# A change to a kernel

A Trainium2 kernel in raw Bass for eight cores. Each change is traced through the code before it is run; then its result is given, and at the end why.

## The inputs

From the reference program:

~~~python
kernel_name = 'mk_prb_d1_jaxref_2048_597602'
def setup_inputs(seed: int = 0):
    np.random.seed(seed)
    _w = jnp.asarray
    def _L0_attn_setup():
        import jax, jax.numpy as jnp
        import numpy as np
        HIDDEN = 2048
        NUM_HEADS = 16
        HEAD_DIM = HIDDEN // NUM_HEADS
        RANK = 64
        BATCH = 1
        SEQ = 2048
        key = jax.random.key(seed)
        k1, k2, k3, k4, k5 = jax.random.split(key, 5)
        s_in = 0.02
        return {'hidden_states': jax.random.normal(k1, (BATCH, SEQ, HIDDEN), jnp.float32), 'Wq': jax.random.normal(k2, (RANK, HIDDEN), jnp.float32) * s_in, 'Wk': jax.random.normal(k3, (RANK, HIDDEN), jnp.float32) * s_in, 'Wv': jax.random.normal(k4, (HIDDEN, HIDDEN), jnp.float32) * s_in, 'Wo': jax.random.normal(k5, (HIDDEN, HIDDEN), jnp.float32) * s_in}
    _L0_attn_in = _L0_attn_setup()
    def _L0_ffn_setup():
        import jax, jax.numpy as jnp
        import numpy as np
        B, S, D, H = (4, 2048, 2048, 8192)
        def fwht(x):
            orig_shape = x.shape
            n = orig_shape[-1]
            x = x.reshape(-1, n)
            h = 1
            while h < n:
                xb = x.reshape(-1, n // (2 * h), 2, h)
                a = xb[:, :, 0, :]
                b = xb[:, :, 1, :]
                x = jnp.stack([a + b, a - b], axis=2).reshape(-1, n)
                h *= 2
            scale = jnp.asarray(1.0 / np.sqrt(n), dtype=x.dtype)
            return (x * scale).reshape(orig_shape)
        key = jax.random.key(seed)
        kx, k1, k2, k3 = jax.random.split(key, 4)
        x = jax.random.normal(kx, (B, S, D), dtype=jnp.float32)
        W1 = jax.random.normal(k1, (H, D), dtype=jnp.float32) * (1.0 / np.sqrt(D))
        W2 = jax.random.normal(k2, (D, H), dtype=jnp.float32) * (1.0 / np.sqrt(H))
        W3 = jax.random.normal(k3, (H, D), dtype=jnp.float32) * (1.0 / np.sqrt(D))
        return {'x': x, 'W1': W1, 'W2': W2, 'W3': W3}
    _L0_ffn_in = _L0_ffn_setup()
    _d = {
        "L0_attn_hidden_states": _L0_attn_in["hidden_states"],
        "L0_attn_Wq": _L0_attn_in["Wq"],
        "L0_attn_Wk": _L0_attn_in["Wk"],
        "L0_attn_Wv": _L0_attn_in["Wv"],
        "L0_attn_Wo": _L0_attn_in["Wo"],
        "L0_ffn_W1": _L0_ffn_in["W1"],
        "L0_ffn_W2": _L0_ffn_in["W2"],
        "L0_ffn_W3": _L0_ffn_in["W3"],
    }
    _x0 = _d["L0_attn_hidden_states"]
    _d["L0_attn_hidden_states"] = jax.random.normal(jax.random.fold_in(jax.random.key(seed), 1), (8, 2048, 2048), dtype=_x0.dtype)
    del _x0
    return _d
~~~

## The kernel

This version passes the check below. Parts that the changes do not touch are left out, as marked.

~~~python
import contextlib
import numpy as np
import ml_dtypes
import concourse.bass as bass
import concourse.mybir as mybir
from concourse.bass_utils import run_bass_kernel_spmd
F32 = mybir.dt.float32
BF16 = mybir.dt.bfloat16
AXX = mybir.AxisListType.X
AF = mybir.ActivationFunctionType
ALU = mybir.AluOpType
BF = ml_dtypes.bfloat16
EPS = 1e-5
KB = 1024
T, D, H, R = 2048, 2048, 8192, 64
DT, TT, HT = D // 128, T // 128, H // 128
NP = HT // 2
NU = 4 * NP
XO = [j + 8 * e for j in range(8) for e in range(2)]
POS = (2, 3, 1, 5, 4, 6, 7)
BANK = (0, 1, 2, 3, 0, 1, 3)
XBLK = {2: 0, 3: 1, 4: 2, 5: 3, 1: 4, 6: 5, 7: 6}
WRAW = {3: 0, 4: 3}
WSUM = {1: 0, 2: 1, 5: 2, 6: 3, 7: 4}
ABLK = {1: 5, 2: 4, 3: 0, 4: 1, 5: 6, 6: 2, 7: 3}
ATTBLK = {1: 5, 2: 4, 3: 0, 4: 3, 5: 6, 6: 2, 7: 1}
BBLK = {1: 2, 2: 0, 3: 5, 4: 6, 5: 1, 6: 4, 7: 3}
DPOS = (3, 5, 2, 4, 1, 6, 7)
DADD = {3: ((1, 1), (3, 1)), 5: ((1, 1), (0, -1)), 2: ((2, 1), (3, -1)), 4: ((2, 1), (0, 1)),
        1: ((0, 1), (3, 1)), 6: ((3, 1),), 7: ((0, -1),)}
DLAST = {5: 1, 4: 2, 6: 3, 7: 0}
DGRP = (4, 0, 1, 2, 3)
NGRP = 2 * 7 * 5
RING = 6
PAIR = (3, 1, 2, 0)
F1_UNITS, F2_UNITS = (2, 61), (64, 124)
def _hadamard(n):
    h = np.array([[1.0]], dtype=np.float64)
    while h.shape[0] < n:
        h = np.block([[h, h], [h, -h]])
    return h
def plan_first_stage():
    place, second, tenants, n = {}, {}, [0] * 4, 0
    def take(key, bufs):
        nonlocal n
        place[key] = (n, bufs[0], tenants[bufs[0]])
        second[key] = tenants[bufs[-1]]
        for b in bufs:
            tenants[b] += 1
        n += 1
    for dt in range(4):
        take(("wvo", 0, dt), [dt])
    rot = 0
    def turn(key):
        nonlocal rot
        take(key, [rot % 4])
        rot += 1
    for dt in range(4, DT):
        turn(("wvo", 0, dt))
        if dt >= 6:
            turn(("xt", dt - 6))
    for i in range(10, TT):
        turn(("xt", i))
        if i >= 11:
            turn(("u", 0, i - 11))
    turn(("qk", 0))
    turn(("qk", 1))
    for i in range(TT):
        take(("sc", i), [0, 1])
        take(("u", 0, i + 5) if i < 11 else ("wvo", 1, i - 7), [2 + i % 2])
    rot = 0
    for dt in range(9, DT):
        turn(("wvo", 1, dt))
    for dt in range(4):
        turn(("wvo", 1, dt))
    for i in range(TT):
        turn(("u", 1, i))
    return place, second, tenants, n
def plan_fold():
    at = [[[] for _ in range(7)] for _ in range(NU)]
    for first, (u0, u1) in ((0, F1_UNITS), (256, F2_UNITS)):
        for i in range(256):
            u, pos = divmod(i * 7 * (u1 - u0) // 256, 7)
            at[u0 + u][pos].append(first + i)
    return at
def build_program():
    nc = bass.Bass("TRN2", target_bir_lowering=False, dynamic_dma_scratch_size=1024)
    x = nc.dram_tensor("x", [T, D], F32, kind="ExternalInput").ap()
    wqk = nc.dram_tensor("wqk", [128, DT * 128], F32, kind="ExternalInput").ap()
    wo = nc.dram_tensor("wo", [2, DT, 128, 1024], F32, kind="ExternalInput").ap()
    wva = nc.dram_tensor("wva", [DT, 128, 512], F32, kind="ExternalInput").ap()
    wvb_ = nc.dram_tensor("wvb_", [DT - 4, 128, DT * 128], F32, kind="ExternalInput").ap()
    w1 = nc.dram_tensor("w1", [NP, 128, 4096], F32, kind="ExternalInput").ap()
    w3 = nc.dram_tensor("w3", [NP, 128, 4096], F32, kind="ExternalInput").ap()
    w2 = nc.dram_tensor("w2", [2 * HT, 128, 1024], F32, kind="ExternalInput").ap()
    h128c = nc.dram_tensor("h128", [128, 128], BF16, kind="ExternalInput").ap()
    h64c = nc.dram_tensor("h64", [128, 64], BF16, kind="ExternalInput").ap()
    idc = nc.dram_tensor("identc", [128, 128], BF16, kind="ExternalInput").ap()
    fconst = nc.dram_tensor("fconst", [128, 2], F32, kind="ExternalInput").ap()
    out = nc.dram_tensor("out", [T, D], F32, kind="ExternalOutput").ap()
    s_t1 = nc.dram_tensor("s_t1", [2 * HT, 2, 64, 2, 512], BF16, kind="Internal").ap()
    s_as = nc.dram_tensor("s_as", [7, 1024, 1024], BF16, kind="Internal").ap()
    s_hs = nc.dram_tensor("s_hs", [7, 2, 128, NP, 512], BF16, kind="Internal").ap()
    s_ws = nc.dram_tensor("s_ws", [7, 128, NP + 8, 1024], BF16, kind="Internal").ap()
    t1_rows = s_t1.rearrange("(h a) c t e x -> a c (t e) h x", h=2)
    as_rows = s_as.rearrange("i p j -> p i j")
    hs_rows = s_hs.rearrange("i s p k t -> s k p i t")
    ws_rows = s_ws.rearrange("i p k d -> k p i d")
    place, second, s1_tenants, s1_tiles = plan_first_stage()
    fold_at = plan_fold()
    stack = contextlib.ExitStack()
    def sem(name):
        return stack.enter_context(nc.semaphore(name))
    const_in, wqk_in = sem("const_in"), sem("wqk_in")
    wo_in = [sem(f"wo_in{i}") for i in range(4)]
    wva_in = [sem(f"wva_in{i}") for i in range(8)]
    wv_in = [sem(f"wv_in{i}") for i in range(2)]
    x_in = [sem(f"x_in{i}") for i in range(3)]
    wo_cast, wva_cast, wv_cast, wva_done = sem("wo_cast"), sem("wva_cast"), sem("wv_cast"), sem("wva_done")
    ln_stats, ln_mean, ln_sd, ln_rstd, ln_bias, ln_norm = (
        sem("ln_stats"), sem("ln_mean"), sem("ln_sd"), sem("ln_rstd"), sem("ln_bias"), sem("ln_norm"))
    s1_full = sem("s1_full")
    s1_free = [sem(f"s1_free{b}") for b in range(4)]
    negm_done, sum_done, recip_done, a_done, as_done = (
        sem("negm_done"), sem("sum_done"), sem("recip_done"), sem("a_done"), sem("as_done"))
    a_out = [sem("a_out0"), sem("a_out1")]
    us_done = sem("us_done")
    u_out = [sem("u_out0"), sem("u_out1")]
    xs_done = sem("xs_done")
    raw_in = [sem(f"raw_in{i}") for i in range(4)]
    wsum = sem("wsum")
    up_full, rcopy, comb, silu_done, hsum = (
        sem("up_full"), sem("rcopy"), sem("comb"), sem("silu_done"), sem("hsum"))
    hid_out = [sem("hid_out0"), sem("hid_out1")]
    w2_in = [sem(f"w2_in{i}") for i in range(8)]
    fold_full, ev1, ev2, fsum = (
        sem("fold_full"), sem("ev1"), sem("ev2"), sem("fsum"))
    t1_out = [sem(f"t1_out{i}") for i in range(4)]
    t1_in = [sem(f"t1_in{i}") for i in range(3)]
    ws_out = [sem("ws_out0"), sem("ws_out1")]
    da_in = [sem(f"da_in{i}") for i in range(RING)]
    db_in = [sem(f"db_in{i}") for i in range(RING)]
    grp_done, pair_full, acc_add = sem("grp_done"), sem("pair_full"), sem("acc_add")
    xr_in = [sem(f"xr_in{i}") for i in range(4)]
    o_out = [sem(f"o_out{i}") for i in range(4)]
    def sbuf(name, w, dt):
        return stack.enter_context(nc.sbuf_tensor(name, [128, w], dt))
    ident = sbuf("ident", 128, BF16)
    cH = sbuf("cH", 128, BF16)
    cH64 = sbuf("cH64", 64, BF16)
    fcb = sbuf("fcb", 2, F32)
    stat6 = sbuf("stat6", 2 * 24, F32)
    mv = sbuf("mv", 4, F32)
    sd = sbuf("sd", 2, F32)
    rstd = sbuf("rstd", 2, F32)
    nbias = sbuf("nbias", 2, F32)
    negm = sbuf("negm", 2, F32)
    asum = sbuf("asum", 4, F32)
    atot = sbuf("atot", 2, F32)
    arcp = sbuf("arcp", 2, F32)
    ps = stack.enter_context(nc.psum_tensor("ps", [128, 4096], F32))
    def at(name, kb, w, dt):
        return nc.alloc_sbuf_tensor_at(name, [128, w], dt, offset=3 * KB + kb * KB)
    xq = at("xq", 0, 7 * 8192, BF16)
    wob = at("wob", 64, DT * 1024, BF16)
    wof = at("wof", 96, 4 * 1024, F32)
    wvf = at("wvf", 112, 2 * 2048, F32)
    wvb = at("wvb", 128, 2 * 2048, BF16)
    wvo = [at("wvo_lo", 136, 8 * 1024, BF16), at("wvo_hi", 200, 8 * 1024, BF16)]
    xbuf = at("xbuf", 152, 3 * D, F32)
    xnbuf = at("xnbuf", 176, 2 * D, BF16)
    wqkb = at("wqkb", 216, DT * 128, BF16)
    qf = at("qf", 152, T, BF16)
    kf = at("kf", 156, T, BF16)
    abuf = at("abuf", 160, 4 * T, BF16)
    asb = at("asb", 176, 3 * 1024, BF16)
    usb = at("usb", 184, 16 * 512, BF16)
    raw = [at(f"raw{i}", kb, 4 * 1024, BF16) for i, kb in enumerate((112, 120, 128, 172))]
    sil = at("sil", 136, 4 * 512, F32)
    lin = at("lin", 144, 2 * 512, F32)
    rbuf = at("rbuf", 148, 2 * 512, F32)
    wset = [at("wset0", 152, 5 * 1024, BF16), at("wset1", 162, 5 * 1024, BF16)]
    hid = at("hid", 180, 16 * 512, BF16)
    w2b = at("w2b", 196, 8 * 1024, BF16)
    t1ev = at("t1ev", 212, 4 * 1024, BF16)
    t1b = at("t1b", 196, 3 * 1024, BF16)
    wsb = at("wsb", 202, 2 * 9 * 512, BF16)
# ... lines 188 to 192 left out
    def cols(t, k, w):
        return t[:, k * w:(k + 1) * w]
    def buf(b):
        return ps[:, b * 1024:(b + 1) * 1024]
    def bank(b):
        return ps[:, b * 512:(b + 1) * 512]
    def blocks(t, w=512):
        return t[:].rearrange("p (s x) -> p s x", x=w)
    def full(key):
        return place[key][0] + 1
    def nslot(total, ring, s):
        return len(range(s, total, ring))
    def wvo_at(dt):
        return wvo[dt // 8][:, (dt % 8) * 1024:(dt % 8 + 1) * 1024]
    def folds(u):
        return [f for of in fold_at[u] for f in of] if 0 <= u < NU else []
# ... lines 209 to 214 left out
    for i in range(TT):
        _, b, before = place["xt", i]
        xt_freed[b] = max(xt_freed.get(b, 0), before + 1)
    def ubank(u, pos):
        return (4 * u + BANK[pos]) % 6
    GATE = {"t": 1, "c12": 2, "w": 3, "c22": 4, "c11": 5}
    LIN = {"t": 1, "c12": 2, "h12": 3, "w": 4, "h21": 5, "c22": 6, "h22": 7, "c11": 8, "h11": 9}
    def step(u, what):
        return (u // 2) * 14 + (5 + LIN[what] if u % 2 else GATE[what])
    def up(u, pos):
        return 7 * u + pos + 1
    def last_unit(p, m):
        return 4 * (p - 1) + 2 + m
    def adds(n, tt):
        k, of = divmod(n, 7)
        whole = sum(len(DADD[i]) for i in DPOS)
        return 4 * (k * whole + sum(len(DADD[i]) for i in DPOS[:of])) + (tt + 1) * len(DADD[DPOS[of]])
    with nc.Block() as block:
        @block.sync
        def _(eng):
            def load_wo(hf, k):
                n = hf * DT + k
                if n >= 4:
                    eng.wait_ge(wo_cast, n - 3)
                eng.dma_start(out=cols(wof, n % 4, 1024), in_=wo[hf, k]).then_inc(wo_in[n % 4], 16)
            def load_wv(n):
                hf, i = divmod(n, 12) if n < 24 else (1, n - 24 + 12)
                if n == 0:
                    eng.wait_ge(wva_cast, 12)
                if n == 1:
                    eng.wait_ge(wva_cast, 16)
                if n >= 2:
                    eng.wait_ge(wv_cast, n - 1)
                src = wvb_[i] if i < 12 else wva[(i - 12) * 4:(i - 11) * 4].rearrange("k p c -> p k c")
                eng.dma_start(out=cols(wvf, n % 2, 2048), in_=src).then_inc(wv_in[n % 2], 16)
            def load_x(i):
                if i >= 3:
                    eng.wait_ge(ln_norm, i - 2)
                t = XO[i]
                eng.dma_start(out=cols(xbuf, i % 3, D), in_=x[t * 128:(t + 1) * 128, :]).then_inc(x_in[i % 3], 16)
# ... lines 255 to 280 left out
            def load_t1(n):
                if n == 0:
                    eng.wait_ge(fold_full, 512)
                    for s in range(4):
                        eng.wait_ge(t1_out[s], 16 * 32)
                if n >= 3:
                    eng.wait_ge(fold_full, 512 + 2 * (n - 3) + 2)
                a, c = (n // 4) + NP * (n % 2), (n // 2) % 2
                eng.dma_start(out=cols(t1b, n % 3, 1024).rearrange("p (h x) -> p h x", h=2),
                              in_=t1_rows[a, c]).then_inc(t1_in[n % 3], 16)
            def store_hid(g):
                p, q = divmod(g, 2)
                eng.wait_ge(hsum, 3 * (g + 1))
                eng.dma_start(out=hs_rows[q, p], in_=blocks(hid)[:, 1 + 7 * q:8 + 7 * q, :]).then_inc(hid_out[q], 16)
            def load_group(n):
# ... lines 296 to 319 left out
                else:
                    for j in range(8):
                        eng.dma_start(out=cols(da[slot], j, 512),
                                      in_=s_as[ATTBLK[m], s * 512:(s + 1) * 512, j * 128:(j + 1) * 128],
                                      transpose=True).then_inc(da_in[slot], 16)
            for u in range(NU):
                if u == NU - 2:
# ... lines 327 to 343 left out
        def _(eng):
            def cast_wo(hf, k):
                n = hf * DT + k
                if hf == 1 and k == 0:
                    eng.wait_ge(s1_full, full(("wvo", 0, DT - 1)))
                eng.wait_ge(wo_in[n % 4], 16 * (n // 4 + 1))
                eng.tensor_copy(out=cols(wob, k, 1024), in_=cols(wof, n % 4, 1024)).then_inc(wo_cast, 1)
            def cast_wv(n):
                eng.wait_ge(wv_in[n % 2], 16 * (n // 2 + 1))
                if n == 0:
                    eng.wait_ge(wva_done, 12)
                if n == 1:
                    eng.wait_ge(s1_full, full(("wvo", 0, 3)))
                if 2 <= n < 26:
                    eng.wait_ge(s1_full, full(("wvo", (n - 2) // 12, 4 + (n - 2) % 12)))
                if n >= 26:
                    eng.wait_ge(wva_done, 15 + n - 25)
                eng.tensor_copy(out=cols(wvb, n % 2, 2048), in_=cols(wvf, n % 2, 2048)).then_inc(wv_cast, 1)
# ... lines 362 to 371 left out
            def load_raw(n):
                if n == 0:
                    eng.wait_ge(wv_cast, 28)
                    eng.wait_ge(s1_full, full(("wvo", 1, 3)))
                if n == 3:
                    eng.wait_ge(as_done, 5 * 8)
                    for b in range(2):
                        eng.wait_ge(a_out[b], 32 * 4)
                if n >= 4:
                    eng.wait_ge(up_full, up(last_unit((n - 4) // 2 + 1, n % 2), 4))
                eng.dma_start(out=raw[n % 4][:], in_=(w1, w3)[n % 2][n // 2]).then_inc(raw_in[n % 4], 16)
            def load_w2(n):
                if n == 0:
                    eng.wait_ge(s1_full, s1_tiles)
                    for b in range(2):
                        eng.wait_ge(u_out[b], 16 * 8)
                if n >= 8:
                    eng.wait_ge(fold_full, 4 * (n - 8) + 4)
                eng.dma_start(out=cols(w2b, n % 8, 1024), in_=w2[n]).then_inc(w2_in[n % 8], 16)
# ... lines 391 to 418 left out
        def _(eng):
# ... lines 420 to 428 left out
                eng.bn_aggr(out=mv[:, b * 2:b * 2 + 2], in_=stat6[:, b * 24:(b + 1) * 24]).then_inc(ln_mean, 1)
                eng.wait_ge(ln_sd, i + 1)
                eng.reciprocal(out=rstd[:, b:b + 1], in_=sd[:, b:b + 1]).then_inc(ln_rstd, 1)
                eng.wait_ge(ln_rstd, i + 1)
                eng.wait_ge(ln_mean, i + 1)
                eng.scalar_tensor_tensor(out=nbias[:, b:b + 1], in0=mv[:, b * 2:b * 2 + 1], scalar=-1.0,
                                         in1=rstd[:, b:b + 1], op0=ALU.mult, op1=ALU.mult).then_inc(ln_bias, 1)
            def evict_wvo(hf, dt):
                n, b, _ = place["wvo", hf, dt]
                eng.wait_ge(s1_full, n + 1)
                eng.tensor_copy(out=wvo_at(dt), in_=buf(b)).then_inc(s1_free[b], 1)
            evict_wvo(0, 0)
            evict_wvo(0, 2)
            for i in range(12):
                layernorm(i)
                evict_wvo(0, 4 + i)
            for i in range(12, TT):
                layernorm(i)
            def u_sums(hf, j):
                n, b, before = place["u", hf, 2 * j + 1]
                g = hf * 8 + j
                base = 1 + 7 * (g % 2)
                eng.wait_ge(s1_free[b], before + 1)
                n, b, before = place["u", hf, 2 * j]
                eng.wait_ge(s1_free[b], before + 1)
                right_sums(blocks(usb), base, 0, 15, us_done)
            def right_sums(v, base, b12, b21, done):
                eng.tensor_tensor(out=v[:, base + 2:base + 4, :], in0=v[:, base:b21 + 1:b21 - base, :],
                                  in1=v[:, base + 1:base + 2, :].to_broadcast([128, 2, 512]),
                                  op=ALU.add).then_inc(done, 1)
                eng.tensor_tensor(out=v[:, base + 4, :], in0=v[:, base, :], in1=v[:, b12, :],
                                  op=ALU.add).then_inc(done, 1)
                eng.tensor_tensor(out=v[:, base + 5, :], in0=v[:, b12, :], in1=v[:, base + 1, :],
                                  op=ALU.subtract).then_inc(done, 1)
                eng.tensor_tensor(out=v[:, base + 6, :], in0=v[:, b21, :], in1=v[:, base, :],
                                  op=ALU.subtract).then_inc(done, 1)
            def softmax_end(i):
                e = i % 2
                eng.wait_ge(s1_free[1], second["sc", i] + 1)
                eng.wait_ge(s1_free[0], place["sc", i][2] + 1)
                eng.tensor_tensor(out=atot[:, e:e + 1], in0=asum[:, 2 * e:2 * e + 1], in1=asum[:, 2 * e + 1:2 * e + 2],
                                  op=ALU.add).then_inc(sum_done, 1)
                eng.wait_ge(sum_done, i + 1)
                eng.reciprocal(out=arcp[:, e:e + 1], in_=atot[:, e:e + 1]).then_inc(recip_done, 1)
                eng.wait_ge(recip_done, i + 1)
                rows = cols(abuf, i % 4, T)
                eng.tensor_scalar(out=rows, in0=rows, scalar1=arcp[:, e:e + 1],
                                  scalar2=None, op0=ALU.mult).then_inc(a_done, 1)
            def a_sums(j):
                v, o = blocks(abuf, 1024)[:, 4 * (j % 2):4 * (j % 2) + 4, :], blocks(asb, 1024)
                eng.wait_ge(a_done, 2 * j + 2)
                if j >= 1:
                    eng.wait_ge(a_out[(j - 1) % 2], 32 * ((j - 1) // 2 + 1))
                eng.tensor_tensor(out=o[:, 0, :], in0=v[:, 2, :], in1=v[:, 3, :], op=ALU.add).then_inc(as_done, 1)
                eng.tensor_tensor(out=o[:, 1, :], in0=v[:, 0, :], in1=v[:, 3, :], op=ALU.add).then_inc(as_done, 1)
                eng.tensor_tensor(out=o[:, 2, :], in0=v[:, 0, :], in1=v[:, 1, :], op=ALU.add).then_inc(as_done, 1)
                eng.wait_ge(as_done, 5 * j + 3)
                eng.tensor_tensor(out=v[:, 1, :], in0=v[:, 3, :], in1=v[:, 1, :], op=ALU.subtract).then_inc(as_done, 1)
                eng.tensor_tensor(out=v[:, 2, :], in0=v[:, 2, :], in1=v[:, 0, :], op=ALU.subtract).then_inc(as_done, 1)
            u_sums(0, 0)
            u_sums(0, 1)
            for i in range(TT):
                eng.wait_ge(s1_full, full(("sc", i)))
                eng.reduce_max(out=negm[:, i % 2:i % 2 + 1], in_=ps[:, 0:T], axis=AXX,
                               negate=True).then_inc(negm_done, 1)
                if i >= 1:
                    softmax_end(i - 1)
                if i >= 1 and i % 2 == 0:
                    a_sums(i // 2 - 1)
                if i in (1, 3, 5, 7, 9, 11):
                    u_sums(0, 2 + (i - 1) // 2)
                if i in (12, 14):
                    evict_wvo(1, i - 8)
            softmax_end(TT - 1)
            a_sums(7)
            for dt in range(8, DT, 2):
                evict_wvo(1, dt)
            evict_wvo(1, 0)
            evict_wvo(1, 2)
            def xquarter(i, d):
                return xq[:, i * 8192 + d * 1024:i * 8192 + (d + 2) * 1024]
            eng.wait_ge(s1_full, full(("wvo", 1, 3)))
            for b, before in xt_freed.items():
                eng.wait_ge(s1_free[b], before)
            for dst, p0, p1 in ((4, 0, 3), (5, 0, 1), (6, 2, 3)):
                for d in range(0, 8, 2):
                    eng.tensor_tensor(out=xquarter(dst, d), in0=xquarter(p0, d), in1=xquarter(p1, d),
                                      op=ALU.add).then_inc(xs_done, 1)
            xcol = xq[:].rearrange("p (i d t) -> p i d t", i=7, d=8)
            def w_sums(s, part):
                p, m = divmod(s, 2)
                v, o = blocks(raw[s % 4], 1024), blocks(wset[m], 1024)
                if p >= 1:
                    eng.wait_ge(up_full, up(last_unit(p, m), (2, 3, 6)[part]))
                if part == 0:
                    eng.wait_ge(raw_in[s % 4], 16 * (s // 4 + 1))
                    eng.tensor_tensor(out=o[:, 0:2, :], in0=v[:, 0:3:2, :],
                                      in1=v[:, 3:4, :].to_broadcast([128, 2, 1024]), op=ALU.add).then_inc(wsum, 1)
                if part == 1:
                    eng.tensor_tensor(out=o[:, 2, :], in0=v[:, 0, :], in1=v[:, 1, :], op=ALU.add).then_inc(wsum, 1)
                if part == 2:
                    eng.tensor_tensor(out=o[:, 3:5, :], in0=v[:, 2:4, :], in1=v[:, 0:2, :],
                                      op=ALU.subtract).then_inc(wsum, 1)
            for j in range(8):
                if j == 5:
                    for b in range(2):
                        eng.wait_ge(a_out[b], 32 * 4)
                    for s in range(2):
                        for part in range(3):
                            w_sums(s, part)
                u_sums(1, j)
                eng.wait_ge(s1_full, full(("u", 1, 2 * j + 1)))
                if j == 0:
                    eng.wait_ge(xs_done, 12)
                t = slice(j * 128, (j + 1) * 128)
                eng.tensor_tensor(out=xcol[:, 1, :, t], in0=xcol[:, 1, :, t], in1=xcol[:, 3, :, t],
                                  op=ALU.subtract).then_inc(xs_done, 1)
                eng.tensor_tensor(out=xcol[:, 2, :, t], in0=xcol[:, 2, :, t], in1=xcol[:, 0, :, t],
                                  op=ALU.subtract).then_inc(xs_done, 1)
            def fold_sums(n):
                eng.wait_ge(ev2, 4 * n + 4)
                right_sums(blocks(wsb), 9 * (n % 2) + 1, 9 * (n % 2), 9 * (n % 2) + 8, fsum)
            summed = 0
            def due(u, pos):
                nonlocal summed
                if u % 4 == 3 and u + 1 < NU:
                    w_sums(2 * (u // 4 + 1), pos // 2)
                if u % 4 == 0 and 4 <= u < NU:
                    w_sums(2 * (u // 4) + 1, pos // 2)
                while summed < 2 * NP and quad_end[summed] < 7 * u + pos:
                    fold_sums(summed)
                    summed += 1
# ... lines 561 to 629 left out
            for n in range(14):
                m = DPOS[n % 7]
                for tt in range(4):
# ... lines 633 to 638 left out
                    for qd, sign in DADD[m]:
                        dst = acc[qd * 4 + tt]
                        eng.tensor_tensor(out=dst[:], in0=dst[:], in1=buf(PAIR[tt]),
                                          op=ALU.add if sign > 0 else ALU.subtract).then_inc(acc_add, 1)
        @block.scalar
        def _(eng):
            for k in range(DT):
                eng.wait_ge(wva_in[k % 8], 16 * (k // 8 + 1))
                if k >= 8:
                    eng.wait_ge(wva_done, k - 7)
                eng.activation(out=cols(wvb, k % 8, 512), in_=cols(wvf, k % 8, 512), func=AF.Copy).then_inc(wva_cast, 1)
            def evict_wvo(hf, dt):
                n, b, _ = place["wvo", hf, dt]
                eng.wait_ge(s1_full, n + 1)
                eng.activation(out=wvo_at(dt), in_=buf(b), func=AF.Copy).then_inc(s1_free[b], 1)
            def evict_xt(i):
                n, b, _ = place["xt", i]
                th, c = divmod(XO[i], 8)
                eng.wait_ge(s1_full, n + 1)
                eng.activation(out=xq[:, 0:32768].rearrange("p (dh th d t) -> p dh th d t", dh=2, th=2, d=8)[
                                   :, :, th, :, c * 128:(c + 1) * 128],
                               in_=buf(b).bitcast(BF16).rearrange("p (dh d t) -> p dh d t", dh=2, d=8),
                               func=AF.Copy).then_inc(s1_free[b], 1)
            def evict_u(hf, i):
                n, b, before = place["u", hf, i]
                j, e = divmod(i, 2)
                g = hf * 8 + j
                base = 1 + 7 * (g % 2)
                v = blocks(usb)
                eng.wait_ge(s1_full, n + 1)
                if g >= 1:
                    eng.wait_ge(us_done, 4 * g)
                if g >= 2:
                    eng.wait_ge(u_out[g % 2], 16 * (g // 2))
                dst = v[:, base + 1:16:14 - base, :] if e else v[:, 0:base + 1:base, :]
                eng.activation(out=dst, in_=buf(b).rearrange("p (s x) -> p s x", x=512),
                               func=AF.Copy).then_inc(s1_free[b], 1)
            def store_u(hf, j):
                g = hf * 8 + j
                eng.wait_ge(us_done, 4 * g + 4)
                eng.dma_start(out=ws_rows[NP + j, :, :, hf * 512:(hf + 1) * 512],
                              in_=blocks(usb)[:, 1 + 7 * (g % 2):8 + 7 * (g % 2), :]).then_inc(u_out[g % 2], 16)
            evict_wvo(0, 1)
            evict_wvo(0, 3)
            eng.wait_ge(const_in, 64)
            for i in range(TT):
                b = i % 2
                eng.wait_ge(ln_mean, i + 1)
                eng.activation(out=sd[:, b:b + 1], in_=mv[:, b * 2 + 1:b * 2 + 2], func=AF.Sqrt,
                               bias=fcb[:, 0:1]).then_inc(ln_sd, 1)
                eng.wait_ge(ln_bias, i + 1)
                if i >= 2:
                    eng.wait_ge(s1_full, full(("xt", i - 2)))
                eng.activation(out=cols(xnbuf, b, D), in_=cols(xbuf, i % 3, D), func=AF.Identity,
                               scale=rstd[:, b:b + 1], bias=nbias[:, b:b + 1]).then_inc(ln_norm, 1)
                if i >= 2:
                    evict_xt(i - 2)
                if i >= 13:
                    evict_u(0, i - 13)
            evict_xt(TT - 2)
            evict_u(0, 3)
            store_u(0, 0)
            evict_xt(TT - 1)
            evict_u(0, 4)
            store_u(0, 1)
            for w in range(2):
                n, b, _ = place["qk", w]
                eng.wait_ge(s1_full, n + 1)
                eng.activation(out=qf[0:R, w * 1024:(w + 1) * 1024], in_=buf(b)[0:R, :], func=AF.Copy)
                eng.activation(out=kf[0:R, w * 1024:(w + 1) * 1024], in_=buf(b)[R:2 * R, :],
                               func=AF.Copy).then_inc(s1_free[b], 1)
            def store_a(j):
                eng.wait_ge(as_done, 5 * j + 5)
                r = slice(j * 128, (j + 1) * 128)
                eng.dma_start(out=as_rows[r, 0:4, :], in_=blocks(abuf, 1024)[:, 4 * (j % 2):4 * (j % 2) + 4, :]
                              ).then_inc(a_out[j % 2], 16)
                eng.dma_start(out=as_rows[r, 4:7, :], in_=blocks(asb, 1024)).then_inc(a_out[j % 2], 16)
            for i in range(TT):
                j, e = i // 2, i % 2
                if i >= 3 and e == 1:
                    store_a(j - 1)
                eng.wait_ge(negm_done, i + 1)
                if j >= 2:
                    eng.wait_ge(a_out[j % 2], 32 * (j // 2))
                for q in range(2):
                    eng.activation(out=abuf[:, (i % 4) * T + q * 1024:(i % 4) * T + (q + 1) * 1024], in_=buf(q),
                                   func=AF.Exp, bias=negm[:, e:e + 1],
                                   accum_out=asum[:, 2 * e + q:2 * e + q + 1]).then_inc(s1_free[q], 1)
                if i < 11:
                    evict_u(0, i + 5)
                    if i % 2 == 1:
                        store_u(0, 2 + (i - 1) // 2)
                elif i % 2 == 0:
                    evict_wvo(1, i - 7)
            store_u(0, 7)
            store_a(7)
            for dt in range(9, DT, 2):
                evict_wvo(1, dt)
            evict_wvo(1, 1)
            evict_wvo(1, 3)
            for i in range(TT):
                evict_u(1, i)
                if i % 2 == 1 and i >= 3:
                    store_u(1, i // 2 - 1)
            store_u(1, 7)
            def copy_r2(u):
                eng.wait_ge(up_full, up(u, 0))
                if u >= 1:
                    eng.wait_ge(comb, step(u - 1, "c22"))
                eng.activation(out=cols(rbuf, 0, 512), in_=bank(ubank(u, 0)), func=AF.Copy).then_inc(rcopy, 1)
            def copy_r3(u):
                eng.wait_ge(up_full, up(u, 1))
                eng.activation(out=cols(rbuf, 1, 512), in_=bank(ubank(u, 1)), func=AF.Copy).then_inc(rcopy, 1)
            def silu_c21(u):
                eng.wait_ge(comb, step(u, "w"))
                eng.activation(out=cols(sil, 0, 512), in_=bank(ubank(u, 4)), func=AF.Silu).then_inc(silu_done, 1)
            def silu_rest(u):
                eng.wait_ge(comb, step(u, "c11"))
                eng.activation(out=sil[:, 512:2048], in_=sil[:, 512:2048], func=AF.Silu).then_inc(silu_done, 1)
            def fold_evict(f):
                eng.wait_ge(fold_full, 4 * (f // 2) + 4 if f < 256 else f + 257)
                src = bank(6 + f % 2)
                if f < 256:
                    n = f // 2
                    if f % 2 == 0 and n >= 4:
                        eng.wait_ge(t1_out[n % 4], 16 * (n // 4))
                    if f == 0:
                        for b in range(2):
                            eng.wait_ge(u_out[b], 16 * 8)
                    eng.activation(out=t1ev[:, (n % 4) * 1024 + (f % 2) * 512:(n % 4) * 1024 + (f % 2 + 1) * 512],
                                   in_=src, func=AF.Copy).then_inc(ev1, 1)
                else:
                    n, j = divmod(f - 256, 4)
# ... lines 772 to 776 left out
                    if f == 256:
                        for s in range(4):
                            eng.wait_ge(t1_out[s], 16 * 32)
                    eng.activation(out=blocks(wsb)[:, base + (0, 1, 8, 2)[j], :], in_=src, func=AF.Copy,
                                   scale=float(1.0 / np.sqrt(H))).then_inc(ev2, 1)
            def store_t1(n):
                eng.wait_ge(ev1, 2 * n + 2)
                t, c = divmod(n, 2)
                eng.dma_start(out=s_t1[:, c, t].rearrange("p e x -> p (e x)"), in_=cols(t1ev, n % 4, 1024)).then_inc(t1_out[n % 4], 16)
            def store_ws(n):
                p, c = divmod(n, 2)
                eng.wait_ge(fsum, 4 * n + 4)
                eng.dma_start(out=ws_rows[p, :, :, c * 512:(c + 1) * 512],
                              in_=blocks(wsb)[:, 9 * (n % 2) + 1:9 * (n % 2) + 8, :]).then_inc(ws_out[n % 2], 16)
            def fold_evicts(u, pos):
                for f in fold_at[u][pos]:
                    fold_evict(f)
                    if f < 256 and f % 2 == 0 and f >= 2:
                        store_t1(f // 2 - 1)
                    if f == 255:
                        store_t1(127)
                    if f >= 260 and f % 4 == 1:
                        store_ws((f - 256) // 4 - 1)
# ... lines 800 to 826 left out
        def _(eng):
            def take(key):
                n, b, before = place[key]
                if before:
                    eng.wait_ge(s1_free[b], before)
                return b
            def wvo_mm(b, lhs, k, first, last):
                for o in range(2):
                    mm = eng.matmul(ps[:, b * 1024 + o * 512:b * 1024 + (o + 1) * 512], lhs,
                                    wob[:, k * 1024 + o * 512:k * 1024 + (o + 1) * 512], start=first, stop=last)
                return mm
            def do_wvo(hf, dt):
                n = hf * 12 + dt - 4
                eng.wait_ge(wv_cast, n + 1)
                b = take(("wvo", hf, dt))
                for k in range(DT):
                    if hf == 1 and dt == 4:
                        eng.wait_ge(wo_cast, DT + k + 1)
                    mm = wvo_mm(b, wvb[:, (n % 2) * 2048 + k * 128:(n % 2) * 2048 + (k + 1) * 128], k,
                                k == 0, k == DT - 1)
                mm.then_inc(s1_full, 1)
            def do_xt(i):
                eng.wait_ge(ln_norm, i + 1)
                b = take(("xt", i))
                pb = buf(b).bitcast(BF16)
                for d in range(DT):
                    mm = eng.transpose(pb[:, d * 128:(d + 1) * 128],
                                       xnbuf[:, (i % 2) * D + d * 128:(i % 2) * D + (d + 1) * 128], ident[:])
                mm.then_inc(s1_full, 1)
            def xtile(d, t):
                o = ((d // 8) * 2 + t // 8) * 8192 + (d % 8) * 1024 + (t % 8) * 128
                return xq[:, o:o + 128]
            def do_u(hf, i):
                b = take(("u", hf, i))
                for d in range(DT):
                    for o in range(2):
                        mm = eng.matmul(ps[:, b * 1024 + o * 512:b * 1024 + (o + 1) * 512], xtile(d, XO[i]),
                                        wvo_at(d)[:, o * 512:(o + 1) * 512], start=(d == 0), stop=(d == DT - 1))
                mm.then_inc(s1_full, 1)
            for dt in range(4):
                take(("wvo", 0, dt))
            for k in range(DT):
                eng.wait_ge(wva_cast, k + 1)
                eng.wait_ge(wo_cast, k + 1)
                for dt in range(4):
                    mm = wvo_mm(dt, wvb[:, (k % 8) * 512 + dt * 128:(k % 8) * 512 + (dt + 1) * 128], k,
                                k == 0, k == DT - 1)
                    if k == DT - 1:
                        mm.then_inc(s1_full, 1)
                if k < DT - 1:
                    mm.then_inc(wva_done, 1)
            eng.wait_ge(const_in, 64)
            for dt in range(4, DT):
                do_wvo(0, dt)
                if dt >= 6:
                    do_xt(dt - 6)
            def wvo_evicted(hf):
                for dt in range(DT):
                    _, b, before = place["wvo", hf, dt]
                    eng.wait_ge(s1_free[b], before + 1)
            for i in range(10, TT):
                do_xt(i)
                if i == 11:
                    wvo_evicted(0)
                if i >= 11:
                    for e in (i - 11,):
                        _, b, before = place["xt", e]
                        eng.wait_ge(s1_free[b], before + 1)
                    do_u(0, i - 11)
            for b, before in xt_freed.items():
                eng.wait_ge(s1_free[b], before)
            eng.wait_ge(wqk_in, 16)
            for w in range(2):
                b = take(("qk", w))
                for d in range(DT):
                    for o in range(2):
                        c = ((d // 8) * 2 + w) * 8192 + (d % 8) * 1024 + o * 512
                        mm = eng.matmul(ps[:, b * 1024 + o * 512:b * 1024 + (o + 1) * 512], cols(wqkb, d, 128),
                                        xq[:, c:c + 512], start=(d == 0), stop=(d == DT - 1))
                mm.then_inc(s1_full, 1)
            for i in range(TT):
                if i == 0:
                    for w in range(2):
                        _, b, before = place["qk", w]
                        eng.wait_ge(s1_free[b], before + 1)
                before = place["sc", i][2]
                eng.wait_ge(s1_free[0], before)
                eng.wait_ge(s1_free[1], second["sc", i])
                t = XO[i]
                for o in range(4):
                    mm = eng.matmul(ps[:, o * 512:(o + 1) * 512], qf[0:R, t * 128:(t + 1) * 128],
                                    kf[0:R, o * 512:(o + 1) * 512], start=True, stop=True)
                mm.then_inc(s1_full, 1)
                if i < 11:
                    do_u(0, i + 5)
                else:
                    do_wvo(1, i - 7)
            for dt in range(9, DT):
                do_wvo(1, dt)
            for dt in range(4):
                take(("wvo", 1, dt))
            for kq in range(4):
                n = 24 + kq
                eng.wait_ge(wv_cast, n + 1)
                for dt in range(4):
                    for k in range(kq * 4, kq * 4 + 4):
                        c = (n % 2) * 2048 + (k % 4) * 512 + dt * 128
                        mm = wvo_mm(place["wvo", 1, dt][1], wvb[:, c:c + 128], k, k == 0, k == DT - 1)
                    if kq == 3:
                        mm.then_inc(s1_full, 1)
                if kq < 3:
                    mm.then_inc(wva_done, 1)
            wvo_evicted(1)
            for i in range(TT):
                do_u(1, i)
            def do_fold(f):
                if f == 0:
                    eng.wait_ge(s1_free[3], s1_tenants[3])
                if f >= 258:
                    eng.wait_ge(ev2, f - 257)
                elif f >= 256:
                    eng.wait_ge(ev1, f - 1)
                elif f >= 2:
                    eng.wait_ge(ev1, f)
                if f < 256:
                    n = f // 2
                    eng.wait_ge(w2_in[n % 8], 16 * (n // 8 + 1))
                    for h in range(2):
                        for e in range(2):
                            c = (n % 8) * 1024 + h * 512
                            eng.matmul(bank(6 + e)[64 * h:64 * h + 64, :], cH64[64 * e:64 * e + 64, :],
                                       w2b[64 * e:64 * e + 64, c:c + 512], start=True, stop=True,
                                       tile_position=(64 * e, 64 * h)).then_inc(fold_full, 1)
                else:
                    n, j = divmod(f - 256, 4)
                    row, right = ((0, 1), (0, 0), (1, 0), (1, 1))[j]
                    l = 2 * n + row
                    eng.wait_ge(t1_in[l % 3], 16 * (l // 3 + 1))
                    lhs, c = cH, (l % 3) * 1024 + (0 if right else 512)
                    eng.matmul(bank(6 + f % 2), lhs[:], t1b[:, c:c + 512], start=True, stop=True).then_inc(fold_full, 1)
            def product(u, pos):
                p, q, m = u // 4, (u // 2) % 2, u % 2
                s = 2 * p + m
                if q == 0:
                    if pos in (0, 2):
                        eng.wait_ge(wsum, 3 * s + 1)
                    if pos in (1, 4):
                        eng.wait_ge(raw_in[s % 4], 16 * (s // 4 + 1))
                    if pos == 3:
                        eng.wait_ge(wsum, 3 * s + 2)
                    if pos >= 5:
                        eng.wait_ge(wsum, 3 * s + 3)
                if u == 0 and pos == 0:
                    eng.wait_ge(xs_done, 20)
# ... lines 981 to 1008 left out
                for d in range(8):
                    mm = eng.matmul(bank(ubank(u, pos)),
                                    lhs[:, c * 1024 + d * 128:c * 1024 + (d + 1) * 128],
                                    xq[:, XBLK[i] * 8192 + d * 1024 + q * 512:XBLK[i] * 8192 + d * 1024 + (q + 1) * 512],
                                    start=(d == 0 and pos < 4), stop=(d == 7), skip_group_check=True)
                mm.then_inc(up_full, 1)
            for u in range(NU):
                for pos in range(7):
# ... lines 1017 to 1020 left out
            for n in range(NGRP):
# ... lines 1022 to 1025 left out
                for tt in range(4):
# ... lines 1027 to 1033 left out
                    for kk in range(8):
                        for c in range(2):
                            mm = eng.matmul(ps[:, PAIR[tt] * 1024 + c * 512:PAIR[tt] * 1024 + (c + 1) * 512],
                                            da[slot][:, kk * 512 + tt * 128:kk * 512 + (tt + 1) * 128],
                                            db[slot][:, kk * 1024 + c * 512:kk * 1024 + (c + 1) * 512],
                                            start=(i == 0 and kk == 0), stop=(i == 4 and kk == 7))
                    if i == 4:
                        mm.then_inc(pair_full, 1)
                if i < 4:
                    mm.then_inc(grp_done, 1)
    stack.close()
    return nc
def kernel(L0_attn_hidden_states, L0_attn_Wq, L0_attn_Wk, L0_attn_Wv, L0_attn_Wo,
           L0_ffn_W1, L0_ffn_W2, L0_ffn_W3):
    x = np.ascontiguousarray(np.asarray(L0_attn_hidden_states, dtype=np.float32))
    B = x.shape[0]
    nc = build_program()
    def up_pieces(w):
        w = np.asarray(w, np.float32).reshape(2, NP, 128, 2, 8, 128)
        return np.ascontiguousarray(w.transpose(1, 5, 0, 3, 4, 2)).reshape(NP, 128, 4096)
# ... lines 1054 to 1057 left out
    common = {
# ... lines 1059 to 1066 left out
        "h64": np.tile(_hadamard(64), (2, 1)).astype(BF),
        "identc": np.eye(128).astype(BF),
        "fconst": np.tile(np.array([[EPS, 0.0]], np.float32), (128, 1)),
# ... lines 1070 to 1074 left out
~~~

## The check

Each version is built for the chip and then run in the instruction-level simulator with its race detector on. The run must end, and the outputs must be finite and agree with the reference within bounds. A version can fail by a data race, a semaphore race, a deadlock, NaN or inf, wrong values, a read of memory that it has not written, or a refusal by the build. The simulator fills memory that was never written with NaN and refuses most reads of bytes that still belong to an earlier tile.

## Change 1, to the kernel above

~~~diff
--- before.py
+++ after.py
@@ -47,7 +47,7 @@
         second[key] = tenants[bufs[-1]]
         for b in bufs:
             tenants[b] += 1
-        n += 1
+        n += key[0] != "sc"
     for dt in range(4):
         take(("wvo", 0, dt), [dt])
     rot = 0
@@ -123,6 +123,7 @@
     s1_free = [sem(f"s1_free{b}") for b in range(4)]
     negm_done, sum_done, recip_done, a_done, as_done = (
         sem("negm_done"), sem("sum_done"), sem("recip_done"), sem("a_done"), sem("as_done"))
+    q_done, sc_full = sem("q_done"), sem("sc_full")
     a_out = [sem("a_out0"), sem("a_out1")]
     us_done = sem("us_done")
     u_out = [sem("u_out0"), sem("u_out1")]
@@ -487,8 +488,13 @@
                 eng.tensor_tensor(out=v[:, 2, :], in0=v[:, 2, :], in1=v[:, 0, :], op=ALU.subtract).then_inc(as_done, 1)
             u_sums(0, 0)
             u_sums(0, 1)
+            for w in range(2):
+                n, b, _ = place["qk", w]
+                eng.wait_ge(s1_full, n + 1)
+                for r in (0, R):
+                    eng.tensor_copy(out=qf[r:r + R, w * 1024:(w + 1) * 1024], in_=buf(b)[0:R, :]).then_inc(q_done, 1)
             for i in range(TT):
-                eng.wait_ge(s1_full, full(("sc", i)))
+                eng.wait_ge(sc_full, 4 * i + 4)
                 eng.reduce_max(out=negm[:, i % 2:i % 2 + 1], in_=ps[:, 0:T], axis=AXX,
                                negate=True).then_inc(negm_done, 1)
                 if i >= 1:
@@ -704,8 +710,8 @@
             for w in range(2):
                 n, b, _ = place["qk", w]
                 eng.wait_ge(s1_full, n + 1)
-                eng.activation(out=qf[0:R, w * 1024:(w + 1) * 1024], in_=buf(b)[0:R, :], func=AF.Copy)
-                eng.activation(out=kf[0:R, w * 1024:(w + 1) * 1024], in_=buf(b)[R:2 * R, :],
+                eng.activation(out=kf[0:R, w * 1024:(w + 1) * 1024], in_=buf(b)[R:2 * R, :], func=AF.Copy)
+                eng.activation(out=kf[R:2 * R, w * 1024:(w + 1) * 1024], in_=buf(b)[R:2 * R, :],
                                func=AF.Copy).then_inc(s1_free[b], 1)
             def store_a(j):
                 eng.wait_ge(as_done, 5 * j + 5)
@@ -909,14 +915,16 @@
                     for w in range(2):
                         _, b, before = place["qk", w]
                         eng.wait_ge(s1_free[b], before + 1)
+                    eng.wait_ge(q_done, 4)
                 before = place["sc", i][2]
                 eng.wait_ge(s1_free[0], before)
                 eng.wait_ge(s1_free[1], second["sc", i])
                 t = XO[i]
                 for o in range(4):
-                    mm = eng.matmul(ps[:, o * 512:(o + 1) * 512], qf[0:R, t * 128:(t + 1) * 128],
-                                    kf[0:R, o * 512:(o + 1) * 512], start=True, stop=True)
-                mm.then_inc(s1_full, 1)
+                    r = R * (o % 2)
+                    eng.matmul(ps[:, o * 512:(o + 1) * 512], qf[r:r + R, t * 128:(t + 1) * 128],
+                               kf[r:r + R, o * 512:(o + 1) * 512], start=True, stop=True,
+                               tile_position=(r, 0)).then_inc(sc_full, 1)
                 if i < 11:
                     do_u(0, i + 5)
                 else:
~~~

### Trace

1. Hunks in order.
- `n += key[0] != "sc"`: score tiles stop using up an `s1_full` number. `place`, `full()` and `s1_tiles` change.
- Two new semaphores, `q_done` and `sc_full`.
- Vector queue: four `tensor_copy` from the `qk` PSUM buffers into `qf[0:64]` and `qf[64:128]`, each incrementing `q_done`. The `reduce_max` now waits `sc_full >= 4*i+4`.
- Scalar queue: the `qf` copy is gone; `kf[0:64]` and `kf[64:128]` are both filled from `buf(b)[64:128]`, and the second copy increments `s1_free[b]`.
- Tensor queue: wait `q_done >= 4` at i = 0; the four score matmuls alternate row halves with `tile_position=(r, 0)`, and each increments `sc_full`. They no longer touch `s1_full`.

2. Does the renumbering still match the tensor queue's increments? Walk `plan_first_stage`. Four `wvo` tiles take 0..3. Then 12 `wvo` and 10 `xt` come from `dt` 4..15, and 6 `xt` and 5 `u` from i = 10..15, which is 33 turns, so n = 37. `qk 0` gets 37 and `qk 1` gets 38. For i = 0, `("sc", 0)` is stored with n = 39 and leaves n at 39, so `("u", 0, 5)` also gets 39. On the tensor queue, `qk 1` makes `s1_full` 39, the scores add nothing, and `do_u(0, 5)` makes it 40, which is `full(("u", 0, 5))`. Middle trip i = 8: 39+8 = 47 is `u 0 13`, and eight `u` tiles came before it. Last trip i = 15: n = 54 for `wvo 1 8`, again with 15 companions before it. The remaining 7 + 4 + 16 tiles end at 55+27 = 82, so `s1_tiles` = 82. The total of increments is the same: 39+16+27. `load_w2`'s `s1_full >= s1_tiles` can be met.

3. Does any printed line still use the `sc` number? `softmax_end` uses `second["sc", i]` and `place["sc", i][2]`. Those are tenant counts, and the tenants loop is untouched. The tensor queue uses the same two fields. The only printed `full(("sc", i))` was the one replaced. Lines 209 to 214, 362 to 371 and others are unseen, and nothing is assumed about them.

4. Which buffers hold `qk`, and who may overwrite them? The rotation is at 33 and 34, so `qk 0` is in buffer 1 (banks 2, 3) and `qk 1` in buffer 2 (banks 4, 5). Vector reads partitions 0-63, but `s1_free` is incremented only by Scalar. Could a later tile overwrite Vector's source? The next writer of buffer 1 is score 0 and the next of buffer 2 is `do_u(0, 5)`. Both are issued after `eng.wait_ge(q_done, 4)`, and 4 means both copies for both w have completed, because no other line adds to `q_done`. That line closes the write-after-read question.

5. Vector and Scalar may read one bank at the same time. Vector takes `buf(b)[0:R, :]`, quadrants 0 and 1; Scalar takes `buf(b)[R:2 * R, :]`, quadrants 2 and 3. The Trainium skill's PSUM page states that collisions are per bank × 32-partition quadrant, and that different quadrants of one bank run clean. Both accesses only read. A checker that looked at whole banks would be stricter than that, and only this residue is left.

6. Are the new SBUF writes safe against older data? `qf` is at 152..156 and `kf` at 156..160, over `xbuf` slot 0 (152..160). Slot 0 last holds i = 15. Its last reader is the Scalar Identity activation that brings `ln_norm` to 16; `do_xt(15)` waits for 16 and precedes `qk` on the tensor queue; Vector waits `s1_full >= 38`. The chain orders Vector's write after Scalar's read. Vector's own statistics reads feed `ln_mean` and so precede that activation. The upper halves are new partitions of the same range, and the later occupant `wset0` (152..162) is written by Vector at j = 5, after `sc_full >= 64` has been met on the same queue. No overlap is open.

7. Are both halves written before the first read, with the right rows? `qf[r:r + R]` receives `buf(b)[0:R]` for r = 0 and 64, w = 0 and 1, filling 2048 columns. `kf` receives rows 64..127 in both halves. Tensor waits `s1_free` for both `qk` tiles and `q_done >= 4`. The first `kf` activation has no increment of its own; the second, behind it on ScalarE's strict FIFO, carries it. Odd o multiplies Q's copy by K's copy on rows 64..127, and the contraction is still 64 long. Values are unchanged.

8. Operand legality. `tensor_copy` takes fp32 from PSUM at partition 0 and writes bf16 to SBUF at 64; one tensor input, start quadrant aligned. Its output shift of 64 partitions has no rule against it in the skill, which does not state one either way; the held-instruction model treats input and output quadrants separately. For the matmul, the tensor-engine page wants the tile position to match the operands' start partition: lhs and rhs start at r, the output at partition 0, and the position is (r, 0). It matches. Output is 512 fp32, one bank each.

9. Row tiles at once: r = 0 goes to banks 0 and 2, r = 64 to banks 1 and 3. The known danger is two row tiles in one bank at the same time. No bank is shared among the four. The following `do_u` goes to buffers 2 or 3, which are banks 4 to 7. `start=True` clears bits only in its own bank. Nothing to find here.

10. Can `sc_full` be met by other increments? After trip 0 it is 4, and Vector's wait is 4. Trip 1's scores wait `s1_free[0]` and `s1_free[1]`, which Scalar's Exp of trip 0 increments after `negm_done >= 1`, itself after Vector's wait. At i = 8 the wait is 36, at i = 15 it is 64, and the total is 64. No increment runs ahead, and each bank's own matmul is counted.

11. Is there a new cycle? Vector reaches its copies after `u_sums(0, 1)`, which needs `u 0 2` and `u 0 3` evicted. Scalar evicts those before `store_u(0, 1)`, whose `us_done >= 8` comes from that same `u_sums`. Tensor's `qk` needs `xt` evictions and `s1_free`, and nothing from the new copies. Then `q_done` reaches 4 and score 0 starts. The wait graph has no loop.

12. Weighing. Numbering, frees, aliasing, tile positions and counts all close. The riskiest new access is Vector's read of the `qk` buffers outside `s1_free`; `eng.wait_ge(q_done, 4)` closes it. What remains is the simultaneous reading of one bank's different quadrants and the unseen lines. The forecast is a pass.

Verdict before the run: it passes the check (chance of passing: 88 in 100).

### Result

The version passed the check. It also gave the right result on a Trainium2 chip.

## Why change 1 passed

A near version failed with a data race:

~~~text
PsumBankConflict: PSUM bank conflict (core 0): DVE READ(ps) and the earlier Activation READ(ps) both use PSUM bank 2, partitions 0-31, and nothing orders them: the earlier instruction is Activation instruction #74 and engine DVE is only synchronized with Activation instructions through #71.
Prior Instruction I-5977 : ACT Activation out=[dt.bfloat16@qf_53_set:[[2048, 64], [1, 1024]]] in=[dt.float32@ps_set+1024:[[4096, 64], [1, 1024]], 0, 1, 0] func=ActivationFunctionType.Copy 
Current Instruction I-1807 : DVE TensorCopy out=[dt.bfloat16@qf_53_set+131072:[[2048, 64], [1, 1024]]] in=[dt.float32@ps_set+1024:[[4096, 64], [1, 1024]]]  update:S[qk_twice]++1
~~~

From that version to this one:

~~~diff
--- before.py
+++ after.py
@@ -124,5 +124,5 @@
     negm_done, sum_done, recip_done, a_done, as_done = (
         sem("negm_done"), sem("sum_done"), sem("recip_done"), sem("a_done"), sem("as_done"))
-    qk_twice, sc_full = sem("qk_twice"), sem("sc_full")
+    q_done, sc_full = sem("q_done"), sem("sc_full")
     a_out = [sem("a_out0"), sem("a_out1")]
     us_done = sem("us_done")
@@ -492,7 +492,6 @@
                 n, b, _ = place["qk", w]
                 eng.wait_ge(s1_full, n + 1)
-                eng.tensor_copy(out=qf[R:2 * R, w * 1024:(w + 1) * 1024], in_=buf(b)[0:R, :]).then_inc(qk_twice, 1)
-                eng.tensor_copy(out=kf[R:2 * R, w * 1024:(w + 1) * 1024],
-                                in_=buf(b)[R:2 * R, :]).then_inc(qk_twice, 1)
+                for r in (0, R):
+                    eng.tensor_copy(out=qf[r:r + R, w * 1024:(w + 1) * 1024], in_=buf(b)[0:R, :]).then_inc(q_done, 1)
             for i in range(TT):
                 eng.wait_ge(sc_full, 4 * i + 4)
@@ -712,6 +711,6 @@
                 n, b, _ = place["qk", w]
                 eng.wait_ge(s1_full, n + 1)
-                eng.activation(out=qf[0:R, w * 1024:(w + 1) * 1024], in_=buf(b)[0:R, :], func=AF.Copy)
-                eng.activation(out=kf[0:R, w * 1024:(w + 1) * 1024], in_=buf(b)[R:2 * R, :],
+                eng.activation(out=kf[0:R, w * 1024:(w + 1) * 1024], in_=buf(b)[R:2 * R, :], func=AF.Copy)
+                eng.activation(out=kf[R:2 * R, w * 1024:(w + 1) * 1024], in_=buf(b)[R:2 * R, :],
                                func=AF.Copy).then_inc(s1_free[b], 1)
             def store_a(j):
@@ -917,5 +916,5 @@
                         _, b, before = place["qk", w]
                         eng.wait_ge(s1_free[b], before + 1)
-                    eng.wait_ge(qk_twice, 4)
+                    eng.wait_ge(q_done, 4)
                 before = place["sc", i][2]
                 eng.wait_ge(s1_free[0], before)
~~~

The place most likely to break is the pair of engines that start on the same `qk` buffer. Vector and Scalar both wait only for `eng.wait_ge(s1_full, n + 1)`, so nothing orders their reads of `buf(b)`. The kernel holds because the rows are split: Vector's two `tensor_copy` take `in_=buf(b)[0:R, :]`, and both Scalar activations take `buf(b)[R:2 * R, :]`, quadrants 0 and 1 against 2 and 3.

The near version split the work by destination half. Scalar read `buf(b)[0:R, :]` into `qf[0:R]` while Vector read the same rows into `qf[R:2 * R]`. The message names exactly that pair: both read from `ps_set+1024` (buffer 1, where `qk 0` lies) and meet in bank 2, partitions 0-31, with DVE synchronized only through Activation #71 and not #74. The two reads of `buf(b)[R:2 * R, :]` into `kf` are unordered in the same way and likely conflict as well; the message names only the `qf` pair.

The deciding rule comes from the Trainium skill's PSUM page and the message agrees: two engines must not use one bank and quadrant at once, reads against reads included. By that page the near version can raise a collision on the chip too, if the two reads overlap in time (not run there). Reuse of the buffers is held separately by `eng.wait_ge(q_done, 4)` with `s1_free`.

The trace in hindsight. The forecast was right. Step 5 decided it: Vector on quadrants 0 and 1, Scalar on 2 and 3 of one bank. The recount agrees: `qk` tiles numbered 37 and 38 in buffers 1 and 2, 82 tiles in all, `sc_full` waits of 4, 36 and 64. The doubt left in steps 5 and 12, whether a checker would look at whole banks, is settled by the pass, and the chip run gave the right result as well. Step 12 ranked the read outside `s1_free` as riskiest; the near version failed at step 5's place. Step 3 left the unseen lines open without resting on them.

To carry over. When copies out of one PSUM buffer are divided between two engines that wait on the same semaphore, compare the source rows bank by bank and quadrant by quadrant, for reads too. Dividing by destination does not separate the sources.
